# First version of the DLRM pairwise-interaction tower: gathers, bilinear pair products, and a three-layer MLP on hand-placed semaphores

A Trainium2 kernel in raw Bass, reviewed for correctness before it was run.

## The reference

~~~python
import numpy as np
import jax
import jax.numpy as jnp
def _softmax(x, axis=-1):
    return jax.nn.softmax(x, axis=axis)
def _gelu(x):
    return jax.nn.gelu(x, approximate=True)
def _silu(x):
    return jax.nn.silu(x)
def _sigmoid(x):
    return jax.nn.sigmoid(x)
def _layernorm(x, axis=-1, eps=1e-05):
    m = jnp.mean(x, axis=axis, keepdims=True)
    v = jnp.var(x, axis=axis, keepdims=True)
    return (x - m) / jnp.sqrt(v + eps)
def _scatter_add(tgt, idx, src, axis=0):
    return tgt.at[idx].add(src)
def _segment_sum(src, seg, n):
    return jax.ops.segment_sum(src, seg, n)
kernel_name = 'mk_dlrm_tower_d1_rec_r8_37bd3c'
def setup_inputs(seed: int=0):
    np.random.seed(seed)
    _w = jnp.asarray
    def _rec_inputs():
        import jax
        import jax.numpy as jnp
        _tk = jax.random.key(seed)
        dense_ctx = jax.random.normal(jax.random.fold_in(_tk, 190), (512, 16), jnp.float32)
        ids = jnp.stack([jax.random.randint(jax.random.fold_in(_tk, 200 + f), (512,), 0, v, jnp.int32) for f, v in enumerate([1250, 12500, 12500, 1250, 125000, 12500, 12500, 125000, 1250, 1000, 1250, 1000, 1250, 1250, 1250, 12500, 12500, 1250, 1250, 1250, 1000, 1000, 1250, 1250, 12500, 1000, 125000, 1250, 1000, 1250, 1250, 1250, 1250, 1000, 1250, 1250, 1000, 1000, 1000, 1000])], axis=1)
        tbl_0 = 0.05 * jax.random.normal(jax.random.fold_in(_tk, 500 + 0), (1250, 64), jnp.float32)
        tbl_1 = 0.05 * jax.random.normal(jax.random.fold_in(_tk, 500 + 1), (12500, 64), jnp.float32)
        tbl_2 = 0.05 * jax.random.normal(jax.random.fold_in(_tk, 500 + 2), (12500, 64), jnp.float32)
        tbl_3 = 0.05 * jax.random.normal(jax.random.fold_in(_tk, 500 + 3), (1250, 64), jnp.float32)
        tbl_4 = 0.05 * jax.random.normal(jax.random.fold_in(_tk, 500 + 4), (125000, 64), jnp.float32)
        tbl_5 = 0.05 * jax.random.normal(jax.random.fold_in(_tk, 500 + 5), (12500, 64), jnp.float32)
        tbl_6 = 0.05 * jax.random.normal(jax.random.fold_in(_tk, 500 + 6), (12500, 64), jnp.float32)
        tbl_7 = 0.05 * jax.random.normal(jax.random.fold_in(_tk, 500 + 7), (125000, 64), jnp.float32)
        tbl_8 = 0.05 * jax.random.normal(jax.random.fold_in(_tk, 500 + 8), (1250, 64), jnp.float32)
        tbl_9 = 0.05 * jax.random.normal(jax.random.fold_in(_tk, 500 + 9), (1000, 64), jnp.float32)
        tbl_10 = 0.05 * jax.random.normal(jax.random.fold_in(_tk, 500 + 10), (1250, 64), jnp.float32)
        tbl_11 = 0.05 * jax.random.normal(jax.random.fold_in(_tk, 500 + 11), (1000, 64), jnp.float32)
        tbl_12 = 0.05 * jax.random.normal(jax.random.fold_in(_tk, 500 + 12), (1250, 64), jnp.float32)
        tbl_13 = 0.05 * jax.random.normal(jax.random.fold_in(_tk, 500 + 13), (1250, 64), jnp.float32)
        tbl_14 = 0.05 * jax.random.normal(jax.random.fold_in(_tk, 500 + 14), (1250, 64), jnp.float32)
        tbl_15 = 0.05 * jax.random.normal(jax.random.fold_in(_tk, 500 + 15), (12500, 64), jnp.float32)
        tbl_16 = 0.05 * jax.random.normal(jax.random.fold_in(_tk, 500 + 16), (12500, 64), jnp.float32)
        tbl_17 = 0.05 * jax.random.normal(jax.random.fold_in(_tk, 500 + 17), (1250, 64), jnp.float32)
        tbl_18 = 0.05 * jax.random.normal(jax.random.fold_in(_tk, 500 + 18), (1250, 64), jnp.float32)
        tbl_19 = 0.05 * jax.random.normal(jax.random.fold_in(_tk, 500 + 19), (1250, 64), jnp.float32)
        tbl_20 = 0.05 * jax.random.normal(jax.random.fold_in(_tk, 500 + 20), (1000, 64), jnp.float32)
        tbl_21 = 0.05 * jax.random.normal(jax.random.fold_in(_tk, 500 + 21), (1000, 64), jnp.float32)
        tbl_22 = 0.05 * jax.random.normal(jax.random.fold_in(_tk, 500 + 22), (1250, 64), jnp.float32)
        tbl_23 = 0.05 * jax.random.normal(jax.random.fold_in(_tk, 500 + 23), (1250, 64), jnp.float32)
        tbl_24 = 0.05 * jax.random.normal(jax.random.fold_in(_tk, 500 + 24), (12500, 64), jnp.float32)
        tbl_25 = 0.05 * jax.random.normal(jax.random.fold_in(_tk, 500 + 25), (1000, 64), jnp.float32)
        tbl_26 = 0.05 * jax.random.normal(jax.random.fold_in(_tk, 500 + 26), (125000, 64), jnp.float32)
        tbl_27 = 0.05 * jax.random.normal(jax.random.fold_in(_tk, 500 + 27), (1250, 64), jnp.float32)
        tbl_28 = 0.05 * jax.random.normal(jax.random.fold_in(_tk, 500 + 28), (1000, 64), jnp.float32)
        tbl_29 = 0.05 * jax.random.normal(jax.random.fold_in(_tk, 500 + 29), (1250, 64), jnp.float32)
        tbl_30 = 0.05 * jax.random.normal(jax.random.fold_in(_tk, 500 + 30), (1250, 64), jnp.float32)
        tbl_31 = 0.05 * jax.random.normal(jax.random.fold_in(_tk, 500 + 31), (1250, 64), jnp.float32)
        tbl_32 = 0.05 * jax.random.normal(jax.random.fold_in(_tk, 500 + 32), (1250, 64), jnp.float32)
        tbl_33 = 0.05 * jax.random.normal(jax.random.fold_in(_tk, 500 + 33), (1000, 64), jnp.float32)
        tbl_34 = 0.05 * jax.random.normal(jax.random.fold_in(_tk, 500 + 34), (1250, 64), jnp.float32)
        tbl_35 = 0.05 * jax.random.normal(jax.random.fold_in(_tk, 500 + 35), (1250, 64), jnp.float32)
        tbl_36 = 0.05 * jax.random.normal(jax.random.fold_in(_tk, 500 + 36), (1000, 64), jnp.float32)
        tbl_37 = 0.05 * jax.random.normal(jax.random.fold_in(_tk, 500 + 37), (1000, 64), jnp.float32)
        tbl_38 = 0.05 * jax.random.normal(jax.random.fold_in(_tk, 500 + 38), (1000, 64), jnp.float32)
        tbl_39 = 0.05 * jax.random.normal(jax.random.fold_in(_tk, 500 + 39), (1000, 64), jnp.float32)
        _rk = jax.random.fold_in(_tk, 7)
        W_top1 = 0.0354441 * jax.random.normal(jax.random.fold_in(_tk, 801), (796, 512), jnp.float32)
        W_top2 = 0.0441942 * jax.random.normal(jax.random.fold_in(_tk, 802), (512, 256), jnp.float32)
        W_top3 = 0.0625 * jax.random.normal(jax.random.fold_in(_tk, 803), (256, 1), jnp.float32)
        b_top1 = jnp.zeros((512,), jnp.float32)
        b_top2 = jnp.zeros((256,), jnp.float32)
        return (dense_ctx, ids, tbl_0, tbl_1, tbl_2, tbl_3, tbl_4, tbl_5, tbl_6, tbl_7, tbl_8, tbl_9, tbl_10, tbl_11, tbl_12, tbl_13, tbl_14, tbl_15, tbl_16, tbl_17, tbl_18, tbl_19, tbl_20, tbl_21, tbl_22, tbl_23, tbl_24, tbl_25, tbl_26, tbl_27, tbl_28, tbl_29, tbl_30, tbl_31, tbl_32, tbl_33, tbl_34, tbl_35, tbl_36, tbl_37, tbl_38, tbl_39, W_top1, b_top1, W_top2, b_top2, W_top3)
    dense_ctx, ids, tbl_0, tbl_1, tbl_2, tbl_3, tbl_4, tbl_5, tbl_6, tbl_7, tbl_8, tbl_9, tbl_10, tbl_11, tbl_12, tbl_13, tbl_14, tbl_15, tbl_16, tbl_17, tbl_18, tbl_19, tbl_20, tbl_21, tbl_22, tbl_23, tbl_24, tbl_25, tbl_26, tbl_27, tbl_28, tbl_29, tbl_30, tbl_31, tbl_32, tbl_33, tbl_34, tbl_35, tbl_36, tbl_37, tbl_38, tbl_39, W_top1, b_top1, W_top2, b_top2, W_top3 = _rec_inputs()
    def _L0_rec_setup():
        import jax, jax.numpy as jnp
        import numpy as np
        B, N, E = (1024, 40, 64)
        P = N * (N - 1) // 2
        def _pair_indices(n):
            row, col = ([], [])
            for i in range(n - 1):
                for j in range(i + 1, n):
                    row.append(i)
                    col.append(j)
            return (np.asarray(row), np.asarray(col))
        key = jax.random.key(seed)
        k1, k2 = jax.random.split(key)
        inputs = jax.random.normal(k1, (B, N, E), dtype=jnp.float32)
        std = float(np.sqrt(2.0 / (E + E)))
        param = jax.random.normal(k2, (E, P, E), dtype=jnp.float32) * std
        return {'inputs': inputs, 'param': param}
    _L0_rec_all = _L0_rec_setup()
    _L0_rec_in = {k: v for k, v in _L0_rec_all.items() if k in ('param',)}
    del _L0_rec_all
    return {'dense_ctx': dense_ctx, 'ids': ids, 'tbl_0': tbl_0, 'tbl_1': tbl_1, 'tbl_2': tbl_2, 'tbl_3': tbl_3, 'tbl_4': tbl_4, 'tbl_5': tbl_5, 'tbl_6': tbl_6, 'tbl_7': tbl_7, 'tbl_8': tbl_8, 'tbl_9': tbl_9, 'tbl_10': tbl_10, 'tbl_11': tbl_11, 'tbl_12': tbl_12, 'tbl_13': tbl_13, 'tbl_14': tbl_14, 'tbl_15': tbl_15, 'tbl_16': tbl_16, 'tbl_17': tbl_17, 'tbl_18': tbl_18, 'tbl_19': tbl_19, 'tbl_20': tbl_20, 'tbl_21': tbl_21, 'tbl_22': tbl_22, 'tbl_23': tbl_23, 'tbl_24': tbl_24, 'tbl_25': tbl_25, 'tbl_26': tbl_26, 'tbl_27': tbl_27, 'tbl_28': tbl_28, 'tbl_29': tbl_29, 'tbl_30': tbl_30, 'tbl_31': tbl_31, 'tbl_32': tbl_32, 'tbl_33': tbl_33, 'tbl_34': tbl_34, 'tbl_35': tbl_35, 'tbl_36': tbl_36, 'tbl_37': tbl_37, 'tbl_38': tbl_38, 'tbl_39': tbl_39, 'W_top1': W_top1, 'b_top1': b_top1, 'W_top2': W_top2, 'b_top2': b_top2, 'W_top3': W_top3, 'L0_rec_param': _L0_rec_in['param']}
def reference(dense_ctx, ids, tbl_0, tbl_1, tbl_2, tbl_3, tbl_4, tbl_5, tbl_6, tbl_7, tbl_8, tbl_9, tbl_10, tbl_11, tbl_12, tbl_13, tbl_14, tbl_15, tbl_16, tbl_17, tbl_18, tbl_19, tbl_20, tbl_21, tbl_22, tbl_23, tbl_24, tbl_25, tbl_26, tbl_27, tbl_28, tbl_29, tbl_30, tbl_31, tbl_32, tbl_33, tbl_34, tbl_35, tbl_36, tbl_37, tbl_38, tbl_39, W_top1, b_top1, W_top2, b_top2, W_top3, L0_rec_param):
    import jax
    import jax.numpy as jnp
    def _L0_rec_ref(inputs, param):
        import jax, jax.numpy as jnp
        import numpy as np
        B, N, E = (1024, 40, 64)
        P = N * (N - 1) // 2
        def _pair_indices(n):
            row, col = ([], [])
            for i in range(n - 1):
                for j in range(i + 1, n):
                    row.append(i)
                    col.append(j)
            return (np.asarray(row), np.asarray(col))
        n = inputs.shape[1]
        rowidx, colidx = _pair_indices(n)
        p = inputs[:, rowidx]
        q = inputs[:, colidx]
        out = jnp.einsum('bie,fie,bif->bi', p, param, q)
        return out[:, None, :]
    e = jnp.stack([tbl_0[ids[:, 0]], tbl_1[ids[:, 1]], tbl_2[ids[:, 2]], tbl_3[ids[:, 3]], tbl_4[ids[:, 4]], tbl_5[ids[:, 5]], tbl_6[ids[:, 6]], tbl_7[ids[:, 7]], tbl_8[ids[:, 8]], tbl_9[ids[:, 9]], tbl_10[ids[:, 10]], tbl_11[ids[:, 11]], tbl_12[ids[:, 12]], tbl_13[ids[:, 13]], tbl_14[ids[:, 14]], tbl_15[ids[:, 15]], tbl_16[ids[:, 16]], tbl_17[ids[:, 17]], tbl_18[ids[:, 18]], tbl_19[ids[:, 19]], tbl_20[ids[:, 20]], tbl_21[ids[:, 21]], tbl_22[ids[:, 22]], tbl_23[ids[:, 23]], tbl_24[ids[:, 24]], tbl_25[ids[:, 25]], tbl_26[ids[:, 26]], tbl_27[ids[:, 27]], tbl_28[ids[:, 28]], tbl_29[ids[:, 29]], tbl_30[ids[:, 30]], tbl_31[ids[:, 31]], tbl_32[ids[:, 32]], tbl_33[ids[:, 33]], tbl_34[ids[:, 34]], tbl_35[ids[:, 35]], tbl_36[ids[:, 36]], tbl_37[ids[:, 37]], tbl_38[ids[:, 38]], tbl_39[ids[:, 39]]], axis=1)
    z = _L0_rec_ref(e, L0_rec_param)
    z = z.reshape(z.shape[0], -1)
    h = jnp.concatenate([z, dense_ctx], axis=1)
    h = jnp.maximum(h @ W_top1 + b_top1, 0.0)
    h = jnp.maximum(h @ W_top2 + b_top2, 0.0)
    y = h @ W_top3
    return y
_drawn_inputs = setup_inputs
def setup_inputs(seed=0):
    import zlib
    import numpy as np
    out = dict(_drawn_inputs(seed))
    spreads = {'b_top1': (0.0, 0.1), 'b_top2': (0.0, 0.1)}
    factors = {}
    for name, (base, spread) in spreads.items():
        noise = np.random.default_rng([zlib.crc32(name.encode()), seed]).standard_normal(out[name].shape)
        drawn = base * np.exp(spread * noise) if base else spread * noise
        out[name] = jnp.asarray(drawn.astype(out[name].dtype))
    for name, factor in factors.items():
        out[name] = (out[name] * factor).astype(out[name].dtype)
    return out
~~~

## The kernel

A first version; none has passed the check yet.

The kernel gathers 40 embedding fields with indirect DMAs. For each pair (i, j) it forms the bilinear product as a 64-row matmul, a Vector multiply and a 64-wide sum that is shared between Vector and Scalar. Field pairs are walked from the highest down so that gathers, slab loads and compute overlap. Finished column groups of z are transposed and most of layer 1 is accumulated before the last pairs are done, which leaves only group 0 and the small layers for the tail.

~~~python
import concourse.bass as bass
from concourse import mybir
from contextlib import ExitStack
F32 = mybir.dt.float32
U32 = mybir.dt.uint32
ALU = mybir.AluOpType
ACT = mybir.ActivationFunctionType
AX_X = mybir.AxisListType.X
P = 128
U_TILES = 3
SLABS = 3
X_SLOTS = 2
D_SLOTS = 2
A_SLOTS = 4
PAIRS = 8
def plan_units(N, E):
    def first_pair(i):
        return i * (N - 1) - i * (i - 1) // 2
    units = []
    busy = {"vector": 0.0, "scalar": 0.0}
    for k in range(N // 2 - 1, -1, -1):
        for i in (2 * k + 1, 2 * k):
            for j0 in range(i + 1, N, PAIRS):
                n = min(PAIRS, N - j0)
                for half in range(2):
                    busy["vector"] += 70 + 1.04 * 2 * n * E
                    cost = {"vector": 70 + 1.04 * 2 * n * E, "scalar": 2 * n * 220.0}
                    by = min(busy, key=lambda e: busy[e] + cost[e])
                    busy[by] += cost[by]
                    units.append({"k": k, "i": i, "j0": j0, "n": n, "half": half, "by": by,
                                  "pair": first_pair(i) + j0 - i - 1})
    return units
def pairwise_tower_kernel(nc, dense_ctx, ids, tables, param, W_top1, b_top1, W_top2, b_top2, W_top3, out):
    B, N = ids.shape
    E = tables[0].shape[1]
    BB = B // P
    NP = N * (N - 1) // 2
    DC = dense_ctx.shape[1]
    Z = NP + DC
    H1, H2 = W_top2.shape
    G = -(-Z // P)
    M1, M2 = H1 // P, H2 // P
    BANK = 512
    KS = N // 2
    LAST = G - 1
    assert BB == 4 and 2 * E == P and PAIRS * E == BANK and N % 2 == 0
    units = plan_units(N, E)
    NU = len(units)
    steps = [[u for u in range(NU) if units[u]["k"] == k] for k in range(KS)]
    def done_by(engine, u):
        return sum(1 for x in units[:u + 1] if x["by"] == engine)
    def group_units(g):
        lo, hi = g * P, min((g + 1) * P, NP)
        return max(u for u in range(NU) if units[u]["pair"] < hi and units[u]["pair"] + units[u]["n"] > lo)
    with ExitStack() as ctx:
        def sb(name, shape, dt=F32):
            return ctx.enter_context(nc.sbuf_tensor(name, shape, dt))
        def ps(name, shape):
            return ctx.enter_context(nc.psum_tensor(name, shape, F32))
        def sem(name):
            return ctx.enter_context(nc.semaphore(name))
        rows_id = sb("rows_id", [P, BB, N], ids.dtype)
        emb = sb("emb", [P, BB, N, E])
        xT = sb("xT", [P, X_SLOTS, B])
        slab = sb("slab", [P, SLABS, (N - 1) * E])
        prod_v = sb("prod_v", [P, D_SLOTS, 2 * BANK])
        prod_s = sb("prod_s", [P, A_SLOTS, 2 * BANK])
        z = sb("z", [P, BB, Z])
        zT = sb("zT", [P, G, B])
        w1 = sb("w1", [P, G, H1])
        w2 = sb("w2", [P, M1, H2])
        w3 = sb("w3", [P, M2])
        b1 = sb("b1", [P, M1])
        b2 = sb("b2", [P, M2])
        part = sb("part", [P, M1, B])
        h1 = sb("h1", [P, M1, B])
        h2 = sb("h2", [P, M2, B])
        yT = sb("yT", [1, B])
        ident = sb("ident", [P, P])
        upsum = [ps(f"upsum{t}", [P, 2, BANK]) for t in range(U_TILES)]
        tpsum = ps("tpsum", [P, B])
        mpsum = ps("mpsum", [P, B])
        ids_in = sem("ids_in")
        weights_in = sem("weights_in")
        dense_in = sem("dense_in")
        gathered = [sem(f"gathered{k}") for k in range(KS)]
        slab_in = [sem(f"slab_in{s}") for s in range(SLABS)]
        ident_zero = sem("ident_zero")
        ident_ready = sem("ident_ready")
        x_turned = sem("x_turned")
        x_ready = sem("x_ready")
        u_ready = sem("u_ready")
        multiplied = sem("multiplied")
        reduced_v = sem("reduced_v")
        reduced_s = sem("reduced_s")
        m_ready = sem("m_ready")
        m_taken = sem("m_taken")
        h1_ready = sem("h1_ready")
        sum_ready = sem("sum_ready")
        l1_done = sem("l1_done")
        l2_done = sem("l2_done")
        h2_ready = sem("h2_ready")
        y_done = sem("y_done")
        y_ready = sem("y_ready")
        stored = sem("stored")
        def step_before(k):
            return sum(len(steps[x]) for x in range(k + 1, KS))
        def group_rows(g):
            return min(P, Z - g * P)
        def slot(u):
            by = units[u]["by"]
            n = done_by(by, u) - 1
            ring = prod_v if by == "vector" else prod_s
            cols = 2 * units[u]["n"] * E
            return ring[:, n % (D_SLOTS if by == "vector" else A_SLOTS), 0:cols], n
        WEIGHTS = 16 * 6
        block = ctx.enter_context(nc.Block())
        @block.sync
        def _(sp):
            sp.dma_start(rows_id[:], ids.rearrange("(c p) f -> p c f", p=P)).then_inc(ids_in, 16)
            def load_slab(k):
                s = k % SLABS
                if k + SLABS < KS:
                    sp.wait_ge(u_ready, step_before(k + SLABS) + len(steps[k + SLABS]))
                for i in (2 * k, 2 * k + 1):
                    n = N - 1 - i
                    lo = (i % 2) * E
                    first = i * (N - 1) - i * (i - 1) // 2
                    if n:
                        sp.dma_start(slab[lo:lo + E, s, 0:n * E],
                                     param[:, first:first + n, :].rearrange("e q f -> e (q f)")).then_inc(slab_in[s], 16)
            for k in range(KS - 1, KS - 1 - SLABS, -1):
                load_slab(k)
            sp.dma_start(z[:, :, NP:Z], dense_ctx.rearrange("(c p) d -> p c d", p=P)).then_inc(dense_in, 16)
            sp.dma_start(w1[:, 0:LAST, :], W_top1[0:LAST * P, :].rearrange("(g p) n -> p g n", p=P)).then_inc(weights_in, 16)
            sp.dma_start(w1[0:group_rows(LAST), LAST, :], W_top1[LAST * P:Z, :]).then_inc(weights_in, 16)
            sp.dma_start(w2[:], W_top2.rearrange("(m p) n -> p m n", p=P)).then_inc(weights_in, 16)
            sp.dma_start(w3[:], W_top3).then_inc(weights_in, 16)
            sp.dma_start(b1[:], b_top1).then_inc(weights_in, 16)
            sp.dma_start(b2[:], b_top2).then_inc(weights_in, 16)
            for k in range(KS - 1 - SLABS, -1, -1):
                load_slab(k)
            sp.wait_ge(y_ready, 1)
            sp.dma_start(out.rearrange("b o -> o b"), yT[:]).then_inc(stored, 16)
            sp.wait_ge(stored, 16)
        @block.gpsimd
        def _(pool):
            pool.memset(ident[:], 0.0).then_inc(ident_zero, 1)
            pool.wait_ge(ident_zero, 1)
            pool.affine_select(out=ident[:], in_=ident[:], compare_op=ALU.not_equal, fill=1.0, base=0,
                               pattern=[[-1, P]], channel_multiplier=1).then_inc(ident_ready, 1)
            pool.wait_ge(ids_in, 16)
            for k in range(KS - 1, -1, -1):
                for f in (2 * k + 1, 2 * k):
                    for c in range(BB):
                        pool.indirect_dma_start(
                            emb[:, c, f, :], None, tables[f],
                            bass.IndirectOffsetOnAxis(ap=rows_id[:, c, f:f + 1].bitcast(U32), axis=0),
                        ).then_inc(gathered[k], 16)
        @block.tensor
        def _(pe):
            pe.wait_ge(ident_ready, 1)
            mm_count = [0]
            def turn_step(k):
                pe.wait_ge(gathered[k], 16 * 2 * BB)
                if k < KS - 1:
                    pe.wait_ge(x_ready, KS - 1 - k)
                for c in range(BB):
                    last = pe.transpose(tpsum[:, c * P:(c + 1) * P],
                                        emb[:, c, 2 * k:2 * k + 2, :].rearrange("p f e -> p (f e)"), ident[:])
                last.then_inc(x_turned, 1)
            def take_m():
                if mm_count[0]:
                    pe.wait_ge(m_taken, mm_count[0])
                mm_count[0] += 1
            def turn_group(g):
                u = group_units(g)
                if g == LAST:
                    pe.wait_ge(dense_in, 16)
                pe.wait_ge(reduced_v, done_by("vector", u))
                pe.wait_ge(reduced_s, done_by("scalar", u))
                take_m()
                for c in range(BB):
                    last = pe.transpose(mpsum[0:group_rows(g), c * P:(c + 1) * P],
                                        z[:, c, g * P:g * P + group_rows(g)], ident[:])
                last.then_inc(m_ready, 1)
            def layer1_part(m):
                if m == 0:
                    pe.wait_ge(weights_in, WEIGHTS)
                take_m()
                for g in range(LAST, 0, -1):
                    rows = group_rows(g)
                    last = pe.matmul(mpsum[:], w1[0:rows, g, m * P:(m + 1) * P], zT[0:rows, g, :],
                                     start=(g == LAST), stop=(g == 1))
                last.then_inc(m_ready, 1)
            after = {}
            for g in range(LAST, 0, -1):
                after.setdefault(min(group_units(g) + 8, NU - 1), []).append((turn_group, g))
            at = group_units(1) + 12
            for m in range(M1):
                after.setdefault(min(at + 3 * m, NU - 1), []).append((layer1_part, m))
            turn_step(KS - 1)
            for k in range(KS - 1, -1, -1):
                mine = steps[k]
                s, x = k % SLABS, k % X_SLOTS
                dmas = 1 if k == KS - 1 else 2
                before = sum(1 if q == KS - 1 else 2 for q in range(k + SLABS, KS, SLABS))
                pe.wait_ge(slab_in[s], 16 * (before + dmas))
                pe.wait_ge(x_ready, KS - k)
                turn_at = mine[max(0, len(mine) - 4)]
                for u in mine:
                    if u == turn_at and k > 0:
                        turn_step(k - 1)
                    d = units[u]
                    if u >= U_TILES:
                        pe.wait_ge(multiplied, u - U_TILES + 1)
                    lo = (d["i"] % 2) * E
                    c0 = (d["j0"] - d["i"] - 1) * E
                    for q in range(2):
                        c = 2 * d["half"] + q
                        last = pe.matmul(upsum[u % U_TILES][:, q, 0:d["n"] * E],
                                         xT[lo:lo + E, x, c * P:(c + 1) * P],
                                         slab[lo:lo + E, s, c0:c0 + d["n"] * E], start=True, stop=True)
                    last.then_inc(u_ready, 1)
                    for fn, arg in after.get(u, []):
                        fn(arg)
            turn_group(0)
            pe.wait_ge(m_taken, mm_count[0])
            pe.wait_ge(multiplied, NU)
            for m in range(M1):
                pe.matmul(upsum[m // 2][:, m % 2, :], w1[:, 0, m * P:(m + 1) * P], zT[:, 0, :],
                          start=True, stop=True).then_inc(l1_done, 1)
            for m in range(M1):
                pe.wait_ge(h1_ready, m + 1)
                for n in range(M2):
                    last = pe.matmul(upsum[2][:, n, :], w2[:, m, n * P:(n + 1) * P], h1[:, m, :],
                                     start=(m == 0), stop=(m == M1 - 1))
                    if m == M1 - 1:
                        last.then_inc(l2_done, 1)
            for n in range(M2):
                pe.wait_ge(h2_ready, n + 1)
                last = pe.matmul(mpsum[0:1, :], w3[:, n:n + 1], h2[:, n, :], start=(n == 0), stop=(n == M2 - 1))
            last.then_inc(y_done, 1)
        @block.vector
        def _(dve):
            pending = []
            def reduce(u):
                d = units[u]
                ring, n = slot(u)
                dve.wait_ge(multiplied, u + 1)
                c = 2 * d["half"]
                dve.tensor_reduce(z[:, c:c + 2, d["pair"]:d["pair"] + d["n"]],
                                  ring.rearrange("p (c q f) -> p c q f", c=2, f=E), AX_X, ALU.add).then_inc(reduced_v, 1)
            for u in range(NU):
                d = units[u]
                if u == 0 or units[u - 1]["k"] != d["k"]:
                    dve.wait_ge(gathered[d["k"]], 16 * 2 * BB)
                ring, n = slot(u)
                if d["by"] == "vector":
                    if n >= D_SLOTS:
                        dve.wait_ge(reduced_v, n - D_SLOTS + 1)
                elif n >= A_SLOTS:
                    dve.wait_ge(reduced_s, n - A_SLOTS + 1)
                dve.wait_ge(u_ready, u + 1)
                c = 2 * d["half"]
                w = d["n"] * E
                dve.tensor_tensor(ring.rearrange("p (c w) -> p c w", c=2), upsum[u % U_TILES][:, :, 0:w],
                                  emb[:, c:c + 2, d["j0"]:d["j0"] + d["n"], :].rearrange("p c j f -> p c (j f)"),
                                  ALU.mult).then_inc(multiplied, 1)
                if pending:
                    reduce(pending.pop(0))
                if d["by"] == "vector":
                    pending.append(u)
            for u in pending:
                reduce(u)
            for m in range(M1):
                dve.wait_ge(l1_done, m + 1)
                dve.wait_ge(m_taken, LAST + M1)
                dve.tensor_tensor(h1[:, m, :], upsum[m // 2][:, m % 2, :], part[:, m, :], ALU.add).then_inc(sum_ready, 1)
        @block.scalar
        def _(act):
            taken = [0]
            def copy_x(k):
                act.wait_ge(x_turned, KS - k)
                if k + X_SLOTS < KS:
                    act.wait_ge(u_ready, step_before(k + X_SLOTS) + len(steps[k + X_SLOTS]))
                act.activation(xT[:, k % X_SLOTS, :], tpsum[:], ACT.Copy).then_inc(x_ready, 1)
            def copy_group(g):
                taken[0] += 1
                act.wait_ge(m_ready, taken[0])
                rows = group_rows(g)
                act.activation(zT[0:rows, g, :], mpsum[0:rows, :], ACT.Copy).then_inc(m_taken, 1)
            def copy_part(m):
                taken[0] += 1
                act.wait_ge(m_ready, taken[0])
                if m == 0:
                    act.wait_ge(weights_in, WEIGHTS)
                act.activation(part[:, m, :], mpsum[:], ACT.Identity, bias=b1[:, m:m + 1]).then_inc(m_taken, 1)
            def reduce(u):
                d = units[u]
                ring, n = slot(u)
                act.wait_ge(multiplied, u + 1)
                for r in range(2):
                    for q in range(d["n"]):
                        at = (r * d["n"] + q) * E
                        last = act.activation(ring[:, at:at + E], ring[:, at:at + E], ACT.Copy,
                                              accum_out=z[:, 2 * d["half"] + r, d["pair"] + q:d["pair"] + q + 1])
                last.then_inc(reduced_s, 1)
            after = {}
            for g in range(LAST, 0, -1):
                after.setdefault(min(group_units(g) + 8, NU - 1), []).append((copy_group, g))
            at = group_units(1) + 12
            for m in range(M1):
                after.setdefault(min(at + 3 * m, NU - 1), []).append((copy_part, m))
            copy_x(KS - 1)
            late = []
            for k in range(KS - 1, -1, -1):
                mine = steps[k]
                turn_at = mine[max(0, len(mine) - 4)]
                for u in mine:
                    if u == turn_at and k > 0:
                        copy_x(k - 1)
                    for fn, arg in after.get(u, []):
                        late.append((fn, arg))
                    if units[u]["by"] == "scalar":
                        reduce(u)
                    while late:
                        fn, arg = late.pop(0)
                        fn(arg)
            copy_group(0)
            for m in range(M1):
                act.wait_ge(sum_ready, m + 1)
                act.activation(h1[:, m, :], h1[:, m, :], ACT.Relu).then_inc(h1_ready, 1)
            for n in range(M2):
                act.wait_ge(l2_done, n + 1)
                act.activation(h2[:, n, :], upsum[2][:, n, :], ACT.Relu, bias=b2[:, n:n + 1]).then_inc(h2_ready, 1)
            act.wait_ge(y_done, 1)
            act.activation(yT[:], mpsum[0:1, :], ACT.Copy).then_inc(y_ready, 1)
def kernel(**inputs):
    import numpy as np
    import concourse.bacc as bacc
    from concourse.bass_utils import run_bass_kernel_spmd
    nc = bacc.Bacc("TRN2", target_bir_lowering=False, num_devices=1)
    arrays = {}
    def give(name, a):
        a = np.ascontiguousarray(a)
        arrays[name] = a
        return nc.dram_tensor(name, a.shape, mybir.dt.from_np(a.dtype), kind="ExternalInput").ap()
    named = {n: give(n, inputs[n]) for n in ("dense_ctx", "ids", "W_top1", "W_top2")}
    for n in ("b_top1", "b_top2", "W_top3"):
        named[n] = give(n, np.asarray(inputs[n]).reshape(-1, P).T)
    n_fields = inputs["ids"].shape[1]
    tables = [give(f"tbl_{f}", inputs[f"tbl_{f}"]) for f in range(n_fields)]
    param = give("param", np.asarray(inputs["L0_rec_param"]).transpose(2, 1, 0))
    out = nc.dram_tensor("out", (inputs["ids"].shape[0], 1), F32, kind="ExternalOutput").ap()
    pairwise_tower_kernel(nc, tables=tables, param=param, out=out, **named)
    r = run_bass_kernel_spmd(nc, [arrays], core_ids=[0])
    return r.results[0]["out"]
~~~

## The check

The check is the build for the chip, then a run in the instruction-level simulator with its race detector on. The run must end, and the outputs must be finite and agree with the reference within bounds. The ways it can end:

A. it passes
B. a data race: two accesses to the same memory (SBUF, PSUM or DRAM) that nothing orders, a PSUM bank conflict among them
C. a semaphore race: a wait that different increments can meet, or an increment or clear that is not ordered with a wait and can change what the wait sees
D. deadlock or hang: instructions wait on each other for ever, whether the build finds the cycle, the simulator stops, or the run times out
E. NaN or inf turns up in an output or on the way
F. wrong values: finite, but they differ from the reference by more than the check allows
G. a read of memory that was never written or still holds another tile's data, or an access out of bounds
H. the build refuses the kernel: no space, an operand or instruction that the hardware rules do not allow, or a check of the builder such as low-precision accumulation
I. the chip stops the program with an error

## The review, before the run

**Sizes.** B=512, N=40, NP=780, Z=796, G=7, and the last group has 28 rows. There are 115 (i, j0) blocks in two halves, so NU=230. SBUF comes to about 169 KB per partition. PSUM is 3×2 banks for `upsum` plus `tpsum` and `mpsum`, exactly eight.

**upsum.** PE writes tile `u % U_TILES` after `pe.wait_ge(multiplied, u - U_TILES + 1)`. Vector reads it after `u_ready >= u+1`. Only Vector increments `multiplied`, in unit order. The tail reuses the tiles after `wait_ge(multiplied, NU)`, and its overlapping accesses fall in different banks. That satisfies the bank rule in the Trainium skill, "PSUM — Partial Sum Buffer".

**tpsum and xT.** `turn_step(k-1)` follows `x_ready >= KS-k`. `copy_x(k)` waits for `x_turned` and for every unit of step k+2, the previous user of that slot.

**mpsum.** PE and Scalar build the same `after` table. Groups 6..1 come first: `group_units(1)`=199, so its turn is at 207. The parts follow at 211, 214, 217 and 220, and group 0 makes eleven uses. `take_m` waits for all earlier copies, so `zT` groups 6..1 are complete before layer 1. `LAST + M1`=10 covers every `part`.

**Product rings.** Vector unit n waits `reduced_v >= n-1`, and scalar unit n waits `reduced_s >= n-3`. Both mean the previous holder of the slot has been summed. `pending` holds at most one unit, so the reduce being waited for has already been issued. The same-engine read after write is covered by `dve.wait_ge(multiplied, u + 1)`. The Trainium skill, "VectorE: DVE Perf Modes", says program order alone is not enough there.

**Slabs.** Step 19 issues one DMA because i=39 has no pairs; the other steps issue two. `before + dmas` counts this correctly: k=16 waits 16·(1+2). A reload waits for the last matmul of step k+3, so two steps' loads never share a semaphore in flight.

**Other DMA counts.** `weights_in` has six loads against 96, and each `gathered[k]` has eight gathers against 128. All waits are for full totals. Vector reads fields j>i, which belong to steps already waited for.

**Deadlock.** Scalar reaches `copy_group(g)` only after reducing every scalar unit up to `gu+8`. PE reaches the matching transpose after issuing that unit. Vector needs only unit `gu+1` to finish the last reduce the transpose requires. At `turn_at`, Scalar has already freed every earlier scalar slot, so PE can arrive. No cycle was found.

**z.** `group_units` takes the largest overlapping unit, and both reduce counters are waited up to it. The dense columns 780..795 lie only in group 6, which waits for `dense_in`. Vector, Scalar and DMA write disjoint elements.

**Unwritten memory.** Slab reads end at `(N-1-i)*E`, exactly what was loaded. The last group uses only `0:28` of `w1` and `zT`. In the pair multiplies Vector reads only `0:w` of PSUM.

**Layout.** `param` becomes (e, pair, f), so the matmul sums over e and the later sum is over f, as the einsum asks. Field 2k sits on partitions 0–63 and 2k+1 on 64–127, in both `xT` and `slab`. Batch order is c·128+p throughout. Weight rows and reshaped biases match.

**Operands and numerics.** Each Vector multiply or add has one PSUM and one SBUF input. Matmul outputs are at most 512 fp32 columns. Gpsimd touches no PSUM. Everything is fp32. b1 enters through `part`, the Relu follows the full sum, and b2 is applied inside its Relu.

**Least trusted place.** The Scalar reduction, `ACT.Copy` in place with `accum_out=`, signals only on the last of up to 16 activations. It relies on in-order completion and on each instruction starting its own sum. Next is the positional order `AX_X, ALU.add` in `tensor_reduce`, which the code alone cannot confirm.

Chances: A 75%, B 6%, C 2%, D 3%, E 2%, F 3%, G 1%, H 7%, I 1%.

Forecast: A.

## The result

The version passed the check.

## Why

The only run shown is the full version, and it passed. No earlier try and no run with a part left out is shown, so what follows is traced from the code. Each slip below is not run.

**PSUM tiles.** PE waits `pe.wait_ge(multiplied, u - U_TILES + 1)` before it writes `upsum[u % U_TILES]`. That count is reached only after unit u−3, the last user of the tile, has been multiplied. Without the `+ 1`, PE could overwrite a tile that Vector is still reading.

**Slab counts.** Step 19 has i=38 with one pair and i=39 with none. `if n:` therefore issues one DMA, and `dmas = 1 if k == KS - 1 else 2` matches it. With a plain 2, PE would wait for 32 on a semaphore that had received 16. The next load into that slot, for step 16, waits for step 19's units, so neither side would move.

**Order of loads on the sync queue.** The dense and weight loads come before the loop that reloads slabs. `group_units(6)` is 9, so group 6 is turned after unit 17, inside step 15. PE waits there on `dense_in`, ahead of units 18 and 19. If the dense load stood after the reload loop, the sync queue would be held in `load_slab(12)`, which waits for all of step 15, that is `u_ready` of 20. PE would have reached 18, and the two would wait on each other.

**The delay of eight units.** `after.setdefault(min(group_units(g) + 8, NU - 1), [])` puts a group's turn well after its last unit gu. Vector issues the reduce of a Vector unit gu only in trip gu+1, behind `dve.wait_ge(u_ready, u + 1)`. With no delay, PE would block after unit gu, ahead of unit gu+1's matmuls. If gu were a Vector unit, PE would wait for a reduce that stands behind those matmuls in Vector's order.

**Product rings.** Vector unit n waits for `reduced_v` of n−1, which says unit n−2 has been summed. `pending` never holds more than one unit, so that reduce already stands earlier in Vector's order. The wait on `multiplied` in `reduce` orders the read of the ring after the write to it, on the same engine.

**mpsum.** PE and Scalar build the same table: groups 6..1, then parts at 211, 214, 217 and 220, then group 0. `take_m` makes each use wait for the copy of the one before. A different order on either side could pair a copy with the wrong contents without any semaphore count going wrong.

**Layer sums.** In layer 2 the two sums open at once lie in the two banks of `upsum[2]`, so the `start` of one does not touch the other. The partial sum over groups 6..1 is copied to `part` with b1. Group 0's product is added to it before the Relu.

**Scalar reduction.** `last.then_inc(reduced_s, 1)` stands for up to 16 activations. The pass shows that the race detector accepted this and that the output built on these sums agrees with the reference within the bounds.

The evidence does not show which waits are needed. `dve.wait_ge(m_taken, LAST + M1)`, for one, is already implied: PE waits for eleven copies before it issues the matmuls behind `l1_done`.

## On a chip

A chip run would still have to show that the last of up to 16 `accum_out` activations signals only after the earlier sums have landed in `z`. The Trainium skill, "PSUM — Partial Sum Buffer", gives ScalarE a strict FIFO queue and says an increment attached to an engine instruction fires on its completion, but it does not speak of earlier accumulator writes. No chip run is shown, so the run time there and how well the split by `plan_units` balances the engines are not measured.

## The review in hindsight

The forecast was right. What decided it was counting rather than reading: eleven uses of `mpsum` in one order on both engines, `before + dmas` with the single DMA of step 19, and the ring waits set against the one-deep `pending` list.

The statement that Vector "needs only unit `gu+1`" was the right test for the cycle among PE, Vector and Scalar.

There is one real gap. The deadlock paragraph leaves out the sync queue, whose slab reloads also wait on PE. The conclusion stands because the dense load comes before those waits (the weights are first awaited after unit 211, when every reload's wait is already met), but the review did not check that order.

The review is right that `LAST + M1` covers `part`, though PE's wait for eleven copies already does.

The least trusted place, the Scalar `accum_out` reduction, was a fair choice. The code alone could not settle it; the run did so for the simulator, within the bounds of the check.

## What to carry to other kernels

In a kernel with hand-placed semaphores, include the DMA-issuing queue in the search for a cycle: a load placed behind a waiting reload cannot start until that wait is met. Count the trips that issue fewer DMAs than the rest, and make the waits use the same rule. Where one engine defers work by a step, check that every consumer of that work stands late enough in its own order for the deferred instruction to be reached. Where two engines share one buffer by position, compare the order of uses on both sides as well as the totals.
